# A change to a kernel

A Trainium2 kernel in raw Bass. Each change is traced through the code before it is run; then its result is given, and at the end why.

## The inputs

From the reference program:

~~~python
kernel_name = 'mk_adaln_d1_jaxref_r4_3fa73c'
~~~

The reference program's inputs, by name, type and shape:

~~~text
L0_attn_h_t: float32 [4, 1024, 256]
L0_attn_W_DQ: float32 [256, 32]
L0_attn_b_DQ: float32 [32]
L0_attn_W_UQ: float32 [32, 1024]
L0_attn_b_UQ: float32 [1024]
L0_attn_W_DKV: float32 [256, 32]
L0_attn_b_DKV: float32 [32]
L0_attn_W_UK: float32 [32, 1024]
L0_attn_b_UK: float32 [1024]
L0_attn_W_UV: float32 [32, 1024]
L0_attn_b_UV: float32 [1024]
L0_attn_W_QR: float32 [32, 256]
L0_attn_b_QR: float32 [256]
L0_attn_W_KR: float32 [256, 32]
L0_attn_b_KR: float32 [32]
L0_attn_W_O: float32 [1024, 256]
L0_attn_b_O: float32 [256]
L0_ffn_router_w: float32 [8, 256]
L0_ffn_w1: float32 [8, 256, 1024]
L0_ffn_b1: float32 [8, 1024]
L0_ffn_w2: float32 [8, 1024, 256]
L0_ffn_b2: float32 [8, 256]
L0_c: float32 [4, 256]
L0_wmod: float32 [256, 1536]
~~~

## The kernel

This version passes the check below. Parts that the changes do not touch are left out, as marked.

~~~python
from contextlib import ExitStack
import numpy as np
import concourse.bass as bass
from concourse import mybir
fp32 = mybir.dt.float32
fp16 = mybir.dt.float16
bf16 = mybir.dt.bfloat16
i32 = mybir.dt.int32
u32 = mybir.dt.uint32
ALU = mybir.AluOpType
ACT = mybir.ActivationFunctionType
AX = mybir.AxisListType
P = 128
B, S, D = 4, 1024, 256
H, DK, DC, DR = 8, 128, 32, 32
E, F = 8, 1024
N = B * S
CAP = -(-3 * N // (2 * E))
KD = D // P
ST = S // P
NT = N // P
SLOTS = E * CAP
ET = CAP // P
FT = F // P
HALF = 512
LR = DC + DR
QROWS = 3 * DC + 2
SCALE = float(DK + DR) ** -0.5
# ... lines 29 to 41 stand in the diff
            return ctx.enter_context(nc.semaphore(name))
        def sb(scope, name, shape, dt=fp32):
            return scope.enter_context(nc.sbuf_tensor(name, shape, dt))
        def ps(scope, name, shape, dt=fp32):
            return scope.enter_context(nc.psum_tensor(name, shape, dt))
        ident = sb(ctx, "ident", [P, P])
# ... lines 48 to 50 left out
        mod = sb(ctx, "mod", [P, B, 4, D])
        GA, SB_, CB, GB = range(4)
# ... lines 53 to 55 left out
        b1T = cols[:, 0:64].rearrange("p (e f) -> p e f", e=E)
        rwT = cols[:, 64:80].rearrange("p (e k) -> p k e", e=E)
        rev = sb(ctx, "rev", [P, E])
        first_slot = sb(ctx, "first_slot", [P, E])
# ... lines 60 to 66 stand in the diff
        def wait_apart(eng, *waits):
            waits = [(sm, value if isinstance(value, int) else eng.compute_val(value)) for sm, value in waits]
            eng.wait_ge(const_v, 1)
            for sm, value in waits:
                eng.wait_ge(sm, value)
        inner = ExitStack()
        KA = sb(inner, "KA", [P, N], fp16)
# ... lines 74 to 76 left out
        VV = sb(inner, "VV", [P, NT, VP], fp16)
        GQ = sb(inner, "GQ", [QROWS, H, P], fp16)
        mz = sb(inner, "mz", [P, ST, LR + 1], fp16)
        one = ExitStack()
# ... lines 81 to 92 left out
        iota_i = sb(one, "iota_i", [P, 2 * E + 1], i32)
        silc = sb(one, "silc", [P, B, KD])
        silrep = sb(one, "silrep", [P, B, KD, P])
        bvrep = sb(one, "bvrep", [P, H, P])
        onesrow = sb(one, "onesrow", [1, P])
        shiftT = sb(one, "shiftT", [P, 4, B])
# ... lines 99 to 105 stand in the diff
        rstd = sb(one, "rstd", [P, ST])
        xn = sb(one, "xn", [P, ST, D])
        hT = sb(one, "hT", [P, KD, S])
# ... lines 109 to 121 left out
        const_p = sem("const_p")
# ... lines 123 to 143 left out
        with nc.Block() as block:
            @block.sync
            def _(sp):
                def load(dst, src, sm):
                    sp.dma_start(dst, src).then_inc(sm, 16)
# ... lines 149 to 158 left out
                for r in range(2):
                    row = b_UQ.rearrange("(a n) -> a n", a=1)
# ... lines 161 to 164 left out
                load_x(1)
                load(wo[:], W_O.rearrange("(h d) n -> d h n", d=DK), wo_in)
                load(bo[:], b_O.rearrange("(a n) -> a n", a=1), wo_in)
# ... lines 168 to 177 stand in the diff
                def load(dst, src, sm):
                    ac.dma_start(dst, src).then_inc(sm, 16)
                load(rows[80:88, :], c.rearrange("b (k p) -> (b k) p", p=P), rows_in)
# ... lines 181 to 205 left out
                for b in range(B):
# ... lines 207 to 212 left out
                    nc.scalar.activation(CQ[0:3 * DC, b * S:(b + 1) * S], q_ps[0:3 * DC, :], ACT.Identity,
                                         bias=bq[:]).then_inc(hi_done, 1)
# ... lines 215 to 217 left out
            def _(pool):
                nc.gpsimd.memset(ident[:], 0.0).then_inc(const_p, 1)
                nc.gpsimd.memset(ident16[:], 0.0).then_inc(const_p, 1)
                nc.gpsimd.memset(upto16[:], 1.0).then_inc(const_p, 1)
                pool.wait_ge(const_p, 3)
                for m in (ident, ident16):
                    nc.gpsimd.affine_select(out=m[:], in_=m[:], compare_op=ALU.not_equal, fill=1.0, base=0,
                                            pattern=[[-1, P]], channel_multiplier=1).then_inc(const_p, 1)
# ... lines 226 to 232 stand in the diff
                for n, (dst, value) in enumerate(fills):
                    pool.wait_ge(const_p, 9 + n)
                    nc.gpsimd.memset(dst, value).then_inc(const_p, 1)
                pool.wait_ge(const_p, 15)
                pool.wait_ge(const_v, 2)
                for b in range(B):
                    pool.wait_ge(ln_var, b + 1)
                    nc.gpsimd.tensor_tensor(rstd[:], vare[:], minus_half[:], ALU.pow).then_inc(ln_rstd, 1)
            @block.vector
# ... lines 242 to 247 stand in the diff
                        nc.vector.bn_stats(stats[:, t, :], xs[:, b * ST + t, :]).then_inc(ln_v, 1)
                    v.wait_ge(ln_v, b * (2 * ST) + ST)
                    for t in range(ST):
                        nc.vector.bn_aggr(mv[:, t, :], stats[:, t, :]).then_inc(ln_v, 1)
                    v.wait_ge(ln_v, (b + 1) * (2 * ST))
                    nc.vector.tensor_scalar(vare[:], mv[:, :, 1], EPS, None, ALU.add).then_inc(ln_var, 1)
# ... lines 254 to 341 left out
                def turn(b):
                    for g in range(2):
                        te.wait_ge(ln_xn, b * ST + 4 * g + 4)
                        for k in range(KD):
                            n = 4 * b + 2 * g + k
                            if n >= 2:
                                te.wait_ge(hT_ready, n - 1)
                            for t in range(4):
                                last = nc.tensor.transpose(t_ps[n % 2][:, t * P:(t + 1) * P],
                                                           xn[:, 4 * g + t, k * P:(k + 1) * P], ident[:])
                            last.then_inc(xT_ready, 1)
# ... lines 353 to 435 left out
        projb = latents.enter_context(nc.sbuf_tensor("projb", [P, B, KD, D], fp32, side="right"))
        o_n = latents.enter_context(nc.sbuf_tensor("o_n", [P, NT, D], fp32, side="right"))
# ... lines 438 to 494 left out
        with nc.Block() as block:
# ... lines 496 to 607 left out
                def prepare(b):
                    nc.gpsimd.tensor_tensor(projb[:, b, :, :], proj[:],
                                            mod[:, b, GA, :].unsqueeze(1).broadcast_to([P, KD, D]), ALU.mult).then_inc(scaled, 1)
                    if b:
                        pool.wait_ge(biased, b)
                    nc.gpsimd.tensor_tensor(gbias[:], attn_bias[:], mod[:, b, GA, :], ALU.mult).then_inc(gbias_done, 1)
                    pool.wait_ge(gbias_done, b + 1)
                    nc.gpsimd.tensor_tensor(x1[:, b * ST:(b + 1) * ST, :], x1[:, b * ST:(b + 1) * ST, :],
                                            gbias[:].unsqueeze(1).broadcast_to([P, ST, D]), ALU.add).then_inc(biased, 1)
# ... lines 617 to 638 left out
            def _(v):
# ... lines 640 to 667 left out
                for p, k in slots():
# ... lines 669 to 681 left out
                        query_low(p + 3, 0)
                    if k == 0 and is_head(p + 2):
# ... lines 684 to 692 stand in the diff
        var3 = sb(three, "var3", [P, NT])
        rstd3 = sb(three, "rstd3", [P, NT])
# ... lines 695 to 703 left out
        pos = sb(three, "pos", [P, ST])
        start_of = sb(three, "start_of", [P, ST])
        kept = sb(three, "kept", [P, ST])
# ... lines 707 to 713 stand in the diff
        tr_ps = [ps(three, f"tr_ps{n}", [P, KD, P]) for n in range(2)]
        lp_ps = [ps(three, f"lp_ps{n}", [P, 2, ST, E]) for n in range(2)]
# ... lines 716 to 718 left out
        x1_done = sem("x1_done")
# ... lines 720 to 724 left out
        divided = sem("divided")
        modulated = sem("modulated")
        turned = sem("turned")
        turned_out = sem("turned_out")
        logits = sem("logits")
# ... lines 730 to 738 stand in the diff
        def rounds():
            for g in range(NG + 3):
                for j in range(GROUP):
                    yield g, j, GROUP * g + j
# ... lines 743 to 748 stand in the diff
                    ac.wait_ge(o_turned, n + 1)
                    if n >= 2:
                        ac.wait_ge(projected, n - 1)
                    nc.scalar.activation(stage[:, n % 2, :, :], oT_ps[n % 2][:], ACT.Copy).then_inc(staged, 1)
# ... lines 753 to 759 stand in the diff
                        ac.wait_ge(logits, n - 1)
                    nc.scalar.activation(hsT[:, n % 2, :, :], tr_ps[n % 2][:], ACT.Copy).then_inc(turned_out, 1)
                def exponentials(b):
                    ac.wait_ge(route, b * NROUTE + R_BELOW)
# ... lines 764 to 769 stand in the diff
                    if 0 <= n - SCALE_LAG < NT:
                        divide(n - SCALE_LAG)
                    if 0 <= n - TURN_LAG < NT:
# ... lines 773 to 778 stand in the diff
                    at = slice(g * GROUP, (g + 1) * GROUP)
                    pool.wait_ge(var3_done, g + 1)
# ... lines 781 to 789 stand in the diff
                        pool.wait_ge(modulated, n + ST)
# ... lines 791 to 796 stand in the diff
                    if 0 <= n - SCALE_LAG < NT:
# ... lines 798 to 806 stand in the diff
                def residual(n):
                    v.wait_ge(projected, n + 1)
                    V.tensor_tensor(x1[:, n, :], a_ps[n % 2][:, 0:D], x1[:, n, :], ALU.add).then_inc(x1_done, 1)
                def spread(n):
                    v.wait_ge(x1_done, n + 1)
                    V.bn_stats(st3[:, n, :], x1[:, n, :]).then_inc(stat3, 1)
                def moments(n):
                    v.wait_ge(stat3, n + 1)
                    V.bn_aggr(mv3[:, n, :], st3[:, n, :]).then_inc(mean3, 1)
                def variances(g):
                    at = slice(g * GROUP, (g + 1) * GROUP)
                    v.wait_ge(mean3, (g + 1) * GROUP)
# ... lines 819 to 825 stand in the diff
                rev_w = rev[:].unsqueeze(1).broadcast_to([P, ST, E])
                first_w = first_slot[:].unsqueeze(1).broadcast_to([P, ST, E])
                def choose(b):
                    lg_ps = lp_ps[b % 2][:, 0, :, :]
                    at = b * NROUTE
# ... lines 831 to 848 left out
                def place(b):
                    at = b * NROUTE + 7
                    tiles = slice(b * ST, (b + 1) * ST)
# ... lines 852 to 855 left out
                    V.tensor_reduce(pos[:], picked[:], AX.X, ALU.add).then_inc(route, 1)
                    v.wait_ge(route, at + 2)
                    if b:
                        V.tensor_tensor(earlier[:], earlier[:], seen[:], ALU.add).then_inc(route, 1)
                    else:
# ... lines 861 to 880 stand in the diff
                    if 0 < n <= NT:
                        moments(n - 1)
# ... lines 883 to 886 left out
                        spread(n)
                    if j == 1 and routed_at(g) is not None:
# ... lines 889 to 894 stand in the diff
                def turn_heads(n):
                    if n >= 2:
                        te.wait_ge(staged, n - 1)
                    for k in range(KD):
                        last = nc.tensor.transpose(oT_ps[n % 2][:, k, :], o_n[:, n, k * P:(k + 1) * P], ident[:])
                    last.then_inc(o_turned, 1)
                def project(n):
# ... lines 902 to 904 left out
                    for a in range(KD):
                        last = mm(a_ps[n % 2][:, 0:D], stage[:, n % 2, a, :], projb[:, n // ST, a, :], start=a == 0, stop=a == KD - 1)
                    last.then_inc(projected, 1)
                def turn(n):
                    te.wait_ge(modulated, n + 1)
                    if n >= 2:
                        te.wait_ge(turned_out, n - 1)
                    for k in range(KD):
                        last = nc.tensor.transpose(tr_ps[n % 2][:, k, :], hs[:, n, k * P:(k + 1) * P], ident[:])
                    last.then_inc(turned, 1)
# ... lines 915 to 934 left out
                for g, j, n in rounds():
# ... lines 936 to 941 left out
                    if 0 <= n - TURN_LAG < NT:
                        turn(n - TURN_LAG)
                    if j == 2 and routed_at(g) is not None:
# ... lines 945 to 1192 stand in the diff
def kernel(**inputs):
    import concourse.bacc as bacc
# ... lines 1195 to 1205 left out
~~~

## The check

Each version is built for the chip and then run in the instruction-level simulator with its race detector on. The run must end, and the outputs must be finite and agree with the reference within bounds. A version can fail by a data race, a semaphore race, a deadlock, NaN or inf, wrong values, a read of memory that it has not written, or a refusal by the build. The simulator fills memory that was never written with NaN and refuses most reads of bytes that still belong to an earlier tile. The race detector takes semaphore waits and drains, with what follows from them, as order. Queue order serves between TensorE's matmuls and transposes, except in the row-tile case below; on another engine it does not order a compute instruction's write after an earlier compute instruction's read, whatever the distance. It also counts as data races, when nothing orders them, two engines on one PSUM bank and 32-partition quadrant, reads included; two matmuls from different row tiles of one tiling mode into one bank and quadrant; and two Pool instructions in which different Q7 cores both read or both write the same 16 partitions, the cores being counted from each operand's start partition. A wait on an engine's compute instruction covers its earlier compute instructions. Most reads of SBUF or PSUM bytes last written under another tensor's name are refused, padding included.

## Change 1, to the kernel above

~~~diff
--- before.py
+++ after.py
@@ -29,13 +29,17 @@
 EPS = 1e-5
 VC = 2 * DC + 1
 VP = 2 * DC + 2
+ROW = D + 4
+NOBODY = 1 << 20
 QRING = 3
 def adaln_block(nc, h_t, W_DQ, b_DQ, W_UQ, b_UQ, W_DKV, b_DKV, W_UK, b_UK, W_UV, b_UV, W_QR, b_QR,
                 W_KR, b_KR, W_O, b_O, router_w, w1, b1, w2, b2, c, wmod, out):
     x_tiles = h_t.rearrange("b (t p) d -> p (b t) d", p=P)
     out_tiles = out.rearrange("b (t p) d -> p (b t) d", p=P)
-    xbuf = nc.dram_tensor("xbuf", [SLOTS + P, D], fp32).ap()
-    ybuf = nc.dram_tensor("ybuf", [SLOTS, D], fp32).ap()
+    xbuf = nc.dram_tensor("xbuf", [SLOTS + P, ROW], fp32).ap()
+    tbuf = nc.dram_tensor("tbuf", [N, 2 * D], fp32).ap()
+    tbuf_tiles = tbuf.rearrange("(t p) d -> p t d", p=P)
+    out_rows = out.rearrange("b s d -> (b s) d")
     ctx = ExitStack()
     with ctx:
         def sem(name):
@@ -60,7 +64,6 @@
         trash = sb(ctx, "trash", [P, 1])
         minus_half = sb(ctx, "minus_half", [P, ST])
         x1 = sb(ctx, "x1", [P, NT, D])
-        slot_of = sb(ctx, "slot_of", [P, NT], u32)
         gate_of = sb(ctx, "gate_of", [P, NT])
         zeroed = sem("zeroed")
         const_v = sem("const_v")
@@ -99,7 +102,7 @@
         uqT = sb(one, "uqT", [P, H, P])
         ukvT = sb(one, "ukvT", [P, H, 2 * DC])
         G = sb(one, "G", [QROWS, H, P])
-        zeros = sb(one, "zeros", [P, 7 * D])
+        zeros = sb(one, "zeros", [P, 7, ROW])
         stats = sb(one, "stats", [P, ST, 6])
         mv = sb(one, "mv", [P, ST, 2])
         vare = sb(one, "vare", [P, ST])
@@ -168,10 +171,10 @@
                 load(wm[:, :, 2 * D:6 * D], wm_k[:, :, 2 * D:6 * D], gates_in)
                 load_x(2)
                 load_x(3)
-                sp.wait_ge(const_v, 1)
+                sp.wait_ge(const_v, 3)
                 for n in range((SLOTS + P) // (7 * P)):
                     sp.dma_start(xbuf[n * 7 * P:(n + 1) * 7 * P, :].rearrange("(p r) d -> p (r d)", p=P),
-                                 zeros[:]).then_inc(zeroed, 16)
+                                 zeros[:].rearrange("p r d -> p (r d)")).then_inc(zeroed, 16)
                 sp.wait_ge(zeroed, 16 * ((SLOTS + P) // (7 * P)))
             @block.scalar
             def _(ac):
@@ -226,7 +229,7 @@
                 nc.gpsimd.affine_select(out=upto16[:], in_=upto16[:], compare_op=ALU.is_ge, fill=0.0, base=0,
                                         pattern=[[1, P]], channel_multiplier=-1).then_inc(const_p, 1)
                 nc.gpsimd.iota(iota_i[:, 0:E], pattern=[[-1, E]], base=E, channel_multiplier=0).then_inc(const_p, 1)
-                nc.gpsimd.iota(iota_i[:, E:2 * E], pattern=[[CAP, E]], base=0, channel_multiplier=0).then_inc(const_p, 1)
+                nc.gpsimd.iota(iota_i[:, E:2 * E], pattern=[[CAP, E]], base=-1, channel_multiplier=0).then_inc(const_p, 1)
                 nc.gpsimd.iota(iota_i[:, 2 * E:2 * E + 1], pattern=[[0, 1]], base=SLOTS, channel_multiplier=1).then_inc(const_p, 1)
                 fills = ((ones16[:], 1.0), (onesrow[:], 1.0), (mz[:], 0.0), (VV[:, :, 2 * DC:VP], 1.0),
                          (KB[LR:LR + 1, :], -1.0), (CQ[3 * DC:QROWS, :], 1.0))
@@ -242,6 +245,8 @@
             def _(v):
                 nc.vector.memset(zeros[:], 0.0).then_inc(const_v, 1)
                 nc.vector.memset(minus_half[:], -0.5).then_inc(const_v, 1)
+                v.wait_ge(const_v, 2)
+                nc.vector.memset(zeros[:].bitcast(i32)[:, :, D:D + 1], NOBODY).then_inc(const_v, 1)
                 def spread(b):
                     v.wait_ge(x_in[b], 16)
                     for t in range(ST):
@@ -684,9 +689,25 @@
                         query_low(p + 2, 1)
                 add_halves(HEADS - 1)
         inner.close()
+        four = ExitStack()
+        w1f = sb(four, "w1f", [P, KD, F])
+        w2f = sb(four, "w2f", [P, FT, D])
+        w1h = sb(four, "w1h", [P, 2, KD, F], fp16)
+        w1l = sb(four, "w1l", [P, 2, KD, F], fp16)
+        w2h = sb(four, "w2h", [P, 2, FT, D], fp16)
+        w2l = sb(four, "w2l", [P, 2, FT, D], fp16)
+        w1_e = w1.rearrange("e (k p) f -> e p k f", p=P)
+        w2_e = w2.rearrange("e (f p) d -> e p f d", p=P)
+        w_in = sem("w_in")
+        w_high = sem("w_high")
+        w_low = sem("w_low")
+        tokens_out = sem("tokens_out")
+        gates_out = [sem(f"gates_out{n}") for n in range(2)]
+        scattered = sem("scattered")
         three = ExitStack()
         stage = sb(three, "stage", [P, 2, KD, P])
-        hs = sb(three, "hs", [P, NT, D])
+        hs = sb(three, "hs", [P, NT, ROW])
+        gb_row = sb(three, "gb_row", [P, 2, ST, D])
         hsT = sb(three, "hsT", [P, 2, KD, P])
         st3 = sb(three, "st3", [P, NT, 6])
         mv3 = sb(three, "mv3", [P, NT, 2])
@@ -707,7 +728,6 @@
         slot_f = sb(three, "slot_f", [P, ST])
         moved = sb(three, "moved", [P, ST])
         total = sb(three, "total", [P, ST])
-        recip = sb(three, "recip", [P, ST])
         to_slot = sb(three, "to_slot", [P, NT], u32)
         oT_ps = [ps(three, f"oT_ps{n}", [P, KD, P]) for n in range(2)]
         a_ps = [ps(three, f"a_ps{n}", [P, HALF]) for n in range(2)]
@@ -730,9 +750,10 @@
         exps3 = sem("exps3")
         route = sem("route")
         pos_ready = sem("pos_ready")
-        scattered = sem("scattered")
-        NROUTE = 20
-        R_BELOW, R_ONEHOT, R_TOTAL, R_SLOTS = 2, 5, 15, 18
+        numbered = sem("numbered")
+        weighted = sem("weighted")
+        NROUTE = 17
+        R_BELOW, R_ONEHOT, R_TOTAL, R_GATE, R_SLOTS = 2, 5, 14, 16, 17
         GROUP = 4
         NG = NT // GROUP
         SCALE_LAG, TURN_LAG, SCATTER_LAG = 6, 8, 20
@@ -743,6 +764,24 @@
         def routed_at(g):
             return g // 2 - 2 if g % 2 == 0 and g >= 4 else None
         with nc.Block() as block:
+            @block.sync
+            def _(sp):
+                sp.dma_start(w1f[:], w1_e[0]).then_inc(w_in, 16)
+                sp.dma_start(w2f[:], w2_e[0]).then_inc(w_in, 16)
+                for b in range(B):
+                    tiles = slice(b * ST, (b + 1) * ST)
+                    sp.wait_ge(x1_done, (b + 1) * ST)
+                    sp.dma_start(out_tiles[:, tiles, :], x1[:, tiles, :]).then_inc(tokens_out, 16)
+                    sp.dma_start(tbuf_tiles[:, tiles, 0:D], x1[:, tiles, :]).then_inc(tokens_out, 16)
+                    if b:
+                        sp.wait_ge(weighted, b * ST)
+                        sp.dma_start(tbuf_tiles[:, (b - 1) * ST:b * ST, D:2 * D], gb_row[:, (b - 1) % 2, :, :]).then_inc(gates_out[(b - 1) % 2], 16)
+                sp.wait_ge(weighted, B * ST)
+                sp.dma_start(tbuf_tiles[:, (B - 1) * ST:B * ST, D:2 * D], gb_row[:, (B - 1) % 2, :, :]).then_inc(gates_out[(B - 1) % 2], 16)
+                sp.wait_ge(w_high, 2)
+                sp.wait_ge(w_low, 2)
+                sp.dma_start(w1f[:], w1_e[1]).then_inc(w_in, 16)
+                sp.dma_start(w2f[:], w2_e[1]).then_inc(w_in, 16)
             @block.scalar
             def _(ac):
                 def stage_heads(n):
@@ -753,7 +792,7 @@
                 def divide(n):
                     ac.wait_ge(rstd3_done, n // GROUP + 1)
                     ac.wait_ge(centred, n + 1)
-                    nc.scalar.activation(hs[:, n, :], hs[:, n, :], ACT.Copy, scale=rstd3[:, n:n + 1]).then_inc(divided, 1)
+                    nc.scalar.activation(hs[:, n, 0:D], hs[:, n, 0:D], ACT.Copy, scale=rstd3[:, n:n + 1]).then_inc(divided, 1)
                 def take_turned(n):
                     ac.wait_ge(turned, n + 1)
                     if n >= 2:
@@ -764,6 +803,13 @@
                     if b:
                         ac.wait_ge(route, (b - 1) * NROUTE + R_TOTAL)
                     nc.scalar.activation(ex[:], below[:], ACT.Exp).then_inc(exps3, 1)
+                def weight(n):
+                    b = n // ST
+                    ac.wait_ge(route, b * NROUTE + R_GATE)
+                    if b >= 2:
+                        ac.wait_ge(gates_out[b % 2], 16)
+                    nc.scalar.activation(gb_row[:, b % 2, n % ST, :], mod[:, b, GB, :], ACT.Copy,
+                                         scale=gate_of[:, n:n + 1]).then_inc(weighted, 1)
                 for g, j, n in rounds():
                     if n < NT:
                         stage_heads(n)
@@ -773,6 +819,13 @@
                         take_turned(n - TURN_LAG)
                     if j == 1 and routed_at(g) is not None:
                         exponentials(routed_at(g))
+                    if n - SCATTER_LAG >= 0:
+                        weight(n - SCATTER_LAG)
+                for n in range(NT + 3 * GROUP - SCATTER_LAG, NT):
+                    weight(n)
+                ac.wait_ge(w_in, 32)
+                nc.scalar.activation(w1h[:, 0], w1f[:], ACT.Copy).then_inc(w_high, 1)
+                nc.scalar.activation(w2h[:, 0], w2f[:], ACT.Copy).then_inc(w_high, 1)
             @block.gpsimd
             def _(pool):
                 def power(g):
@@ -781,9 +834,10 @@
                     nc.gpsimd.tensor_tensor(rstd3[:, at], var3[:, at], minus_half[:, 0:GROUP], ALU.pow).then_inc(rstd3_done, 1)
                 def modulate(n):
                     pool.wait_ge(divided, n + 1)
-                    nc.gpsimd.tensor_tensor(hs[:, n, :], hs[:, n, :], mod[:, n // ST, SB_, :], ALU.add).then_inc(modulated, 1)
+                    nc.gpsimd.tensor_tensor(hs[:, n, 0:D], hs[:, n, 0:D], mod[:, n // ST, SB_, :], ALU.add).then_inc(modulated, 1)
                 def scatter(n):
                     if n == 0:
+                        pool.wait_ge(numbered, 2)
                         pool.wait_ge(zeroed, 16 * ((SLOTS + P) // (7 * P)))
                     if n % ST == 0:
                         pool.wait_ge(route, n // ST * NROUTE + R_SLOTS)
@@ -791,6 +845,9 @@
                     nc.gpsimd.indirect_dma_start(
                         out=xbuf, out_offset=bass.IndirectOffsetOnAxis(ap=to_slot[:, n:n + 1], axis=0),
                         in_=hs[:, n, :], in_offset=None).then_inc(scattered, 16)
+                nc.gpsimd.memset(hs[:, :, D:ROW], 0.0).then_inc(numbered, 1)
+                pool.wait_ge(numbered, 1)
+                nc.gpsimd.iota(hs[:].bitcast(i32)[:, :, D], pattern=[[P, NT]], base=0, channel_multiplier=1).then_inc(numbered, 1)
                 for g, j, n in rounds():
                     if j == 0 and 0 < g <= NG:
                         power(g - 1)
@@ -798,9 +855,8 @@
                         modulate(n - SCALE_LAG)
                     if 0 <= n - SCATTER_LAG:
                         scatter(n - SCATTER_LAG)
-                for n in range(NG * GROUP + 3 * GROUP - SCATTER_LAG, NT):
+                for n in range(NT + 3 * GROUP - SCATTER_LAG, NT):
                     scatter(n)
-                pool.wait_ge(scattered, 16 * NT)
             @block.vector
             def _(v):
                 V = nc.vector
@@ -819,7 +875,7 @@
                     V.tensor_scalar(var3[:, at], mv3[:, at, 1], EPS, None, ALU.add).then_inc(var3_done, 1)
                 def centre(n):
                     v.wait_ge(mean3, n + 1)
-                    V.scalar_tensor_tensor(hs[:, n, :], x1[:, n, :], mv3[:, n, 0:1], mod[:, n // ST, CB, :],
+                    V.scalar_tensor_tensor(hs[:, n, 0:D], x1[:, n, :], mv3[:, n, 0:1], mod[:, n // ST, CB, :],
                                            ALU.subtract, ALU.mult).then_inc(centred, 1)
                 def wide(ap):
                     return ap.unsqueeze(2).broadcast_to([P, ST, E])
@@ -861,20 +917,15 @@
                         V.tensor_copy(earlier[:], seen[:]).then_inc(route, 1)
                     v.wait_ge(route, at + 3)
                     V.tensor_scalar(kept[:], pos[:], float(CAP), None, ALU.is_le).then_inc(route, 1)
-                    V.tensor_scalar(moved[:], pos[:], float(CAP), -1.0, ALU.min, ALU.add).then_inc(route, 1)
-                    v.wait_ge(route, at + 6)
-                    V.tensor_tensor(slot_f[:], moved[:], start_of[:], ALU.add).then_inc(route, 1)
+                    V.tensor_tensor(slot_f[:], pos[:], start_of[:], ALU.add).then_inc(route, 1)
                     v.wait_ge(exps3, b + 1)
                     V.tensor_reduce(total[:], ex[:], AX.X, ALU.add).then_inc(route, 1)
+                    v.wait_ge(route, at + 6)
+                    V.scalar_tensor_tensor(moved[:], slot_f[:], trash[:], kept[:], ALU.subtract, ALU.mult).then_inc(route, 1)
                     v.wait_ge(route, at + 7)
-                    V.scalar_tensor_tensor(moved[:], slot_f[:], trash[:], kept[:], ALU.subtract, ALU.mult).then_inc(route, 1)
-                    V.tensor_copy(slot_of[:, tiles], slot_f[:]).then_inc(route, 1)
-                    v.wait_ge(route, at + 9)
+                    V.reciprocal(gate_of[:, tiles], total[:]).then_inc(route, 1)
+                    v.wait_ge(route, at + 8)
                     V.tensor_scalar(to_slot[:, tiles], moved[:], trash[:], None, ALU.add).then_inc(route, 1)
-                    v.wait_ge(route, at + 8)
-                    V.reciprocal(recip[:], total[:]).then_inc(route, 1)
-                    v.wait_ge(route, at + 12)
-                    V.tensor_tensor(gate_of[:, tiles], recip[:], kept[:], ALU.mult).then_inc(route, 1)
                 for g, j, n in rounds():
                     if n < NT:
                         residual(n)
@@ -889,6 +940,10 @@
                         choose(routed_at(g))
                     if j == 3 and routed_at(g) is not None:
                         place(routed_at(g))
+                v.wait_ge(w_high, 1)
+                V.tensor_tensor(w1l[:, 0], w1f[:], w1h[:, 0], ALU.subtract).then_inc(w_low, 1)
+                v.wait_ge(w_high, 2)
+                V.tensor_tensor(w2l[:, 0], w2f[:], w2h[:, 0], ALU.subtract).then_inc(w_low, 1)
             @block.tensor
             def _(te):
                 mm = nc.tensor.matmul
@@ -945,248 +1000,230 @@
                         positions(routed_at(g))
         three.close()
         latents.close()
-        four = ExitStack()
-        w1f = sb(four, "w1f", [P, 2, KD, F])
-        w2f = sb(four, "w2f", [P, 2, FT, D])
-        w1h = sb(four, "w1h", [P, 2, KD, F], fp16)
-        w1l = sb(four, "w1l", [P, 2, KD, F], fp16)
-        w2h = sb(four, "w2h", [P, 2, FT, D], fp16)
-        w2l = sb(four, "w2l", [P, 2, FT, D], fp16)
         b2w = sb(four, "b2w", [P, 2, D])
-        b1c = sb(four, "b1c", [P, 2, FT])
-        xb = sb(four, "xb", [P, 2, ET, D])
+        xb = sb(four, "xb", [P, 2, ET, ROW])
         xh = sb(four, "xh", [P, 2, KD * CAP], fp16)
         xl = sb(four, "xl", [P, 2, KD * CAP], fp16)
-        act_f = sb(four, "act_f", [P, 2, CAP])
+        act_f = sb(four, "act_f", [P, 3, CAP])
         act_h = sb(four, "act_h", [P, FT, CAP], fp16)
         act_l = sb(four, "act_l", [P, FT, CAP], fp16)
-        yo = sb(four, "yo", [P, 2, ET, D])
+        tb = sb(four, "tb", [P, ET, 2 * D])
+        yo = sb(four, "yo", [P, ET, D])
         NW = CAP // 2
+        TURNS = KD * ET // 4
         xt_ps = [ps(four, f"xt_ps{n}", [P, HALF]) for n in range(2)]
         g_ps4 = [ps(four, f"g_ps{n}", [P, 2, HALF]) for n in range(2)]
         y_ps = [ps(four, f"y_ps{n}", [P, HALF]) for n in range(2)]
-        w_in = [sem(f"w_in{n}") for n in range(2)]
         b2_in = [sem(f"b2_in{n}") for n in range(2)]
-        split_w = sem("split_w")
-        split_v = sem("split_v")
+        xb_in = [sem(f"xb_in{n}") for n in range(2)]
         xt_ready = sem("xt_ready")
         xh_done = sem("xh_done")
         xl_done = sem("xl_done")
         up_ready = sem("up_ready")
         gelu_done = sem("gelu_done")
-        act_split = sem("act_split")
+        act_high = sem("act_high")
+        act_low = sem("act_low")
         y_ready = sem("y_ready")
-        y_out = sem("y_out")
-        y_stored = sem("y_stored")
-        w1_e = w1.rearrange("e (k p) f -> e p k f", p=P)
-        w2_e = w2.rearrange("e (f p) d -> e p f d", p=P)
+        y_based = sem("y_based")
+        y_gated = sem("y_gated")
+        y_whole = sem("y_whole")
+        gathered = sem("gathered")
+        returned = [sem(f"returned{s}") for s in range(ET)]
+        tb_clear = sem("tb_clear")
         xb_e = xbuf[0:SLOTS, :].rearrange("(e s p) d -> e p s d", p=P, s=ET)
-        yb_e = ybuf.rearrange("(e s p) d -> e p s d", p=P, s=ET)
-        R3, E8, S6 = (0, 1, 2), tuple(range(FT)), tuple(range(ET))
-        def past(t, u, events, k):
-            return 2 * len(events) * t + ((u + 1) * len(events) + events.index(k) + 1)
-        def experts(body, eng):
-            with eng.Fori(0, E // 2 - 1) as t:
-                for u in range(2):
-                    body(t, u, True)
-            body(E // 2 - 1, 0, True)
-            body(E // 2 - 1, 1, False)
         with nc.Block() as block:
             @block.sync
             def _(sp):
-                def load(e, u):
-                    one_e = lambda a: (a[bass.ds(e, 1)] if not isinstance(e, int) else a[e:e + 1]).rearrange("a p k f -> p (a k) f")
-                    sp.dma_start(xb[:, u, :, :], one_e(xb_e)).then_inc(w_in[u], 16)
-                    sp.dma_start(w1f[:, u, :, :], one_e(w1_e)).then_inc(w_in[u], 16)
-                    sp.dma_start(w2f[:, u, :, :], one_e(w2_e)).then_inc(w_in[u], 16)
-                def load_b2(e, u):
-                    row = b2[bass.ds(e, 1), :] if not isinstance(e, int) else b2[e:e + 1, :]
-                    sp.dma_start(b2w[:, u, :], row.broadcast_to([P, D])).then_inc(b2_in[u], 16)
-                def store(t, u):
-                    e = 2 * t + u
-                    sp.wait_ge(y_out, past(t, u, S6, 5))
-                    dst = (yb_e[bass.ds(e, 1)] if not isinstance(e, int) else yb_e[e:e + 1]).rearrange("a p k f -> p (a k) f")
-                    sp.dma_start(dst, yo[:, u, :, :]).then_inc(y_stored, 16)
-                sp.sem_inc(y_stored, 1)
-                for u in range(2):
-                    load(u, u)
-                    load_b2(u, u)
-                with sp.Fori(0, E // 2 - 1) as t:
-                    for u in range(2):
-                        wait_apart(sp, (split_w, past(t, u, R3, 2)))
-                        sp.wait_ge(split_v, past(t, u, (0, 1), 1))
-                        sp.wait_ge(xt_ready, past(t, u, R3, 2))
-                        load(2 * t + 2 + u, u)
-                        store(t, u)
-                        load_b2(2 * t + 2 + u, u)
-                for u in range(2):
-                    store(E // 2 - 1, u)
-                sp.wait_ge(y_stored, 16 * E + 1)
+                def rows_of(e):
+                    if e >= 2:
+                        sp.wait_ge(xt_ready, TURNS * (e - 1))
+                        for s in range(ET):
+                            sp.wait_ge(returned[s], 16 * (e - 1))
+                    sp.dma_start(xb[:, e % 2, :, :], xb_e[e]).then_inc(xb_in[e % 2], 16)
+                def offset_of(e):
+                    if e >= 2:
+                        sp.wait_ge(y_based, ET * (e - 1))
+                    sp.dma_start(b2w[:, e % 2, :], b2[e:e + 1, :].broadcast_to([P, D])).then_inc(b2_in[e % 2], 16)
+                def weights_of(e):
+                    sp.wait_ge(w_high, 2 * e)
+                    sp.wait_ge(w_low, 2 * e)
+                    sp.dma_start(w1f[:], w1_e[e]).then_inc(w_in, 16)
+                    sp.dma_start(w2f[:], w2_e[e]).then_inc(w_in, 16)
+                sp.wait_ge(scattered, 16 * NT)
+                for e in range(E):
+                    rows_of(e)
+                    offset_of(e)
+                    if e >= 1 and e + 1 < E:
+                        weights_of(e + 1)
+                for s in range(ET):
+                    sp.wait_ge(returned[s], 16 * E)
             @block.gpsimd
             def _(pool):
-                def split(t, u):
-                    t_, u_ = (t, u) if u < 2 else (t + 1, u - 2)
-                    wait_apart(pool, (y_ready, past(t, u - 2, S6, 5)), (w_in[u % 2], 48 * (t_ + 1)))
-                    nc.gpsimd.tensor_scalar(w1h[:, u % 2], w1f[:, u % 2], 1.0, 1.0, ALU.mult, ALU.mult).then_inc(split_w, 1)
-                    nc.gpsimd.tensor_scalar(w2h[:, u % 2], w2f[:, u % 2], 1.0, 1.0, ALU.mult, ALU.mult).then_inc(split_w, 1)
-                    pool.wait_ge(split_w, past(t, u, R3, 1))
-                    nc.gpsimd.tensor_tensor(w2l[:, u % 2], w2f[:, u % 2], w2h[:, u % 2], ALU.subtract).then_inc(split_w, 1)
-                pool.sem_inc(split_w, 3)
-                split(0, 0)
-                def body(t, u, more):
-                    if more:
-                        split(t, u + 1)
-                experts(body, pool)
+                def who(e, s):
+                    return xb[:, e % 2, s, D:D + 1].bitcast(u32)
+                def fetch(e, s):
+                    if e:
+                        pool.wait_ge(y_whole, ET * (e - 1) + s + 1)
+                    nc.gpsimd.indirect_dma_start(
+                        out=tb[:, s, :], out_offset=None, in_=tbuf,
+                        in_offset=bass.IndirectOffsetOnAxis(ap=who(e, s), axis=0),
+                        bounds_check=N - 1, oob_is_err=False).then_inc(gathered, 16)
+                def send(e, s):
+                    pool.wait_ge(y_whole, ET * e + s + 1)
+                    nc.gpsimd.indirect_dma_start(
+                        out=out_rows, out_offset=bass.IndirectOffsetOnAxis(ap=who(e, s), axis=0),
+                        in_=yo[:, s, :], in_offset=None,
+                        bounds_check=N - 1, oob_is_err=False).then_inc(returned[s], 16)
+                nc.gpsimd.memset(tb[:], 0.0).then_inc(tb_clear, 1)
+                pool.wait_ge(tb_clear, 1)
+                pool.wait_ge(tokens_out, 16 * 2 * B)
+                for n in range(2):
+                    pool.wait_ge(gates_out[n], 16 * B // 2)
+                for e in range(E):
+                    pool.wait_ge(xb_in[e % 2], 16 * (e // 2 + 1))
+                    for s in range(ET):
+                        fetch(e, s)
+                    for s in range(ET):
+                        send(e, s)
             @block.scalar
             def _(ac):
-                def rows_high(t, u):
-                    for r in R3:
-                        ac.wait_ge(xt_ready, past(t, u, R3, r))
-                        nc.scalar.activation(xh[:, u % 2, r * HALF:(r + 1) * HALF], xt_ps[r % 2][:], ACT.Copy).then_inc(xh_done, 1)
-                def body(t, u, more):
-                    for f in E8:
-                        ac.wait_ge(up_ready, past(t, u, E8, f))
-                        if f == 0:
-                            ac.wait_ge(split_v, past(t, u, (0, 1), 1))
-                        pu, pf = (u, f - 2) if f >= 2 else (u - 1, f + 6)
-                        ac.wait_ge(act_split, past(t, pu, tuple(range(2 * FT)), 2 * pf + 1))
-                        nc.scalar.activation(act_f[:, f % 2, :].rearrange("p (n c) -> p n c", n=2), g_ps4[f % 2][:, :, 0:NW],
-                                             ACT.Gelu, bias=b1c[:, u, f:f + 1]).then_inc(gelu_done, 1)
-                    if more:
-                        rows_high(t, u + 1)
-                for sm, n in ((xh_done, 3), (gelu_done, FT)):
-                    ac.sem_inc(sm, n)
-                rows_high(0, 0)
-                experts(body, ac)
+                def rows_high(e, r):
+                    ac.wait_ge(xt_ready, TURNS * e + r + 1)
+                    nc.scalar.activation(xh[:, e % 2, r * HALF:(r + 1) * HALF], xt_ps[(TURNS * e + r) % 2][:],
+                                         ACT.Copy).then_inc(xh_done, 1)
+                def gelu(e, f):
+                    i = FT * e + f
+                    ac.wait_ge(up_ready, i + 1)
+                    if i >= 3:
+                        ac.wait_ge(act_low, i - 2)
+                        ac.wait_ge(act_high, i - 2)
+                    nc.scalar.activation(act_f[:, i % 3, :].rearrange("p (n c) -> p n c", n=2), g_ps4[i % 2][:, :, 0:NW],
+                                         ACT.Gelu, bias=b1T[:, e, f:f + 1]).then_inc(gelu_done, 1)
+                def high(e, f):
+                    i = FT * e + f
+                    if e:
+                        ac.wait_ge(y_ready, ET * e)
+                    ac.wait_ge(gelu_done, i + 1)
+                    nc.scalar.activation(act_h[:, f, :], act_f[:, i % 3, :], ACT.Copy).then_inc(act_high, 1)
+                def weights_high(e, which):
+                    if which == 0:
+                        ac.wait_ge(w_in, 32 * (e + 1))
+                    h, w = ((w1h, w1f), (w2h, w2f))[which]
+                    nc.scalar.activation(h[:, e % 2], w[:], ACT.Copy).then_inc(w_high, 1)
+                for r in range(TURNS):
+                    rows_high(0, r)
+                gelu(0, 0)
+                for e in range(E):
+                    high(e, 0)
+                    for f in range(1, FT):
+                        gelu(e, f)
+                        high(e, f)
+                        if f in (3, 5) and e + 1 < E:
+                            weights_high(e + 1, (3, 5).index(f))
+                    if e + 1 < E:
+                        for r in range(TURNS):
+                            rows_high(e + 1, r)
+                        gelu(e + 1, 0)
             @block.vector
             def _(v):
-                def prepare(t, u):
-                    t_, u_ = (t, u) if u < 2 else (t + 1, u - 2)
-                    e = 2 * t + u
-                    v.wait_ge(split_w, past(t, u, R3, 0))
-                    nc.vector.tensor_tensor(w1l[:, u % 2], w1f[:, u % 2], w1h[:, u % 2], ALU.subtract).then_inc(split_v, 1)
-                    v.wait_ge(gelu_done, past(t, u - 2, E8, 7))
-                    src = b1T[:, bass.ds(e, 1), :] if not isinstance(e, int) else b1T[:, e:e + 1, :]
-                    nc.vector.tensor_copy(b1c[:, u % 2, :], src.rearrange("p a f -> p (a f)")).then_inc(split_v, 1)
-                def rows_low(t, u):
-                    for r in R3:
-                        v.wait_ge(xh_done, past(t, u, R3, r))
-                        at = slice(r * HALF, (r + 1) * HALF)
-                        nc.vector.tensor_tensor(xl[:, u % 2, at], xt_ps[r % 2][:], xh[:, u % 2, at], ALU.subtract).then_inc(xl_done, 1)
-                def body(t, u, more):
-                    steps = tuple(range(2 * FT))
-                    for f in E8:
-                        v.wait_ge(gelu_done, past(t, u, E8, f))
-                        nc.vector.tensor_copy(act_h[:, f, :], act_f[:, f % 2, :]).then_inc(act_split, 1)
-                        v.wait_ge(act_split, past(t, u, steps, 2 * f))
-                        nc.vector.tensor_tensor(act_l[:, f, :], act_f[:, f % 2, :], act_h[:, f, :], ALU.subtract).then_inc(act_split, 1)
-                    if more:
-                        rows_low(t, u + 1)
-                        prepare(t, u + 1)
-                    v.wait_ge(b2_in[u], 16 * (t + 1))
-                    v.wait_ge(y_stored, 32 * t + 1)
-                    for s in S6:
-                        v.wait_ge(y_ready, past(t, u, S6, s))
-                        nc.vector.tensor_tensor(yo[:, u, s, :], y_ps[s % 2][:, 0:D], b2w[:, u, :], ALU.add).then_inc(y_out, 1)
-                for sm, n in ((split_v, 2), (xl_done, 3), (act_split, 2 * FT), (y_out, ET)):
-                    v.sem_inc(sm, n)
-                rows_low(0, 0)
-                prepare(0, 0)
-                experts(body, v)
+                V = nc.vector
+                def rows_low(e, r):
+                    at = slice(r * HALF, (r + 1) * HALF)
+                    v.wait_ge(xh_done, TURNS * e + r + 1)
+                    V.tensor_tensor(xl[:, e % 2, at], xt_ps[(TURNS * e + r) % 2][:], xh[:, e % 2, at],
+                                    ALU.subtract).then_inc(xl_done, 1)
+                def low(e, f):
+                    i = FT * e + f
+                    v.wait_ge(act_high, i + 1)
+                    V.tensor_tensor(act_l[:, f, :], act_f[:, i % 3, :], act_h[:, f, :], ALU.subtract).then_inc(act_low, 1)
+                def weights_low(e, which):
+                    v.wait_ge(w_high, 2 * e + which + 1)
+                    h, w, l = ((w1h, w1f, w1l), (w2h, w2f, w2l))[which]
+                    V.tensor_tensor(l[:, e % 2], w[:], h[:, e % 2], ALU.subtract).then_inc(w_low, 1)
+                def base(e, s):
+                    i = ET * e + s
+                    if s == 0:
+                        v.wait_ge(b2_in[e % 2], 16 * (e // 2 + 1))
+                    if e:
+                        v.wait_ge(returned[s], 16 * e)
+                    v.wait_ge(y_ready, i + 1)
+                    V.tensor_tensor(yo[:, s, :], y_ps[s % 2][:, 0:D], b2w[:, e % 2, :], ALU.add).then_inc(y_based, 1)
+                def gate(e, s):
+                    i = ET * e + s
+                    if s == 0:
+                        v.wait_ge(gathered, 16 * ET * (e + 1))
+                    v.wait_ge(y_based, i + 1)
+                    V.tensor_tensor(yo[:, s, :], yo[:, s, :], tb[:, s, D:2 * D], ALU.mult).then_inc(y_gated, 1)
+                def whole(e, s):
+                    i = ET * e + s
+                    v.wait_ge(y_gated, i + 1)
+                    V.tensor_tensor(yo[:, s, :], yo[:, s, :], tb[:, s, 0:D], ALU.add).then_inc(y_whole, 1)
+                for r in range(TURNS):
+                    rows_low(0, r)
+                for e in range(E):
+                    for f in range(FT):
+                        low(e, f)
+                        if f in (4, 6) and e + 1 < E:
+                            weights_low(e + 1, (4, 6).index(f))
+                    if e + 1 < E:
+                        for r in range(TURNS):
+                            rows_low(e + 1, r)
+                    for s in range(ET):
+                        base(e, s)
+                        gate(e, s)
+                        whole(e, s)
             @block.tensor
             def _(te):
                 mm = nc.tensor.matmul
-                def turn(t, u):
-                    t_, u_ = (t, u) if u < 2 else (t + 1, u - 2)
-                    te.wait_ge(w_in[u % 2], 48 * (t_ + 1))
-                    for r in R3:
-                        pu, pr = (u, r - 2) if r >= 2 else (u - 1, r + 1 if r else 2)
-                        te.wait_ge(xl_done, past(t, u, R3, r - 2) if r >= 2 else past(t, u - 1, R3, 2))
+                def turn(e):
+                    te.wait_ge(xb_in[e % 2], 16 * (e // 2 + 1))
+                    for r in range(TURNS):
+                        i = TURNS * e + r
+                        if i >= 2:
+                            te.wait_ge(xl_done, i - 1)
                         for n in range(4 * r, 4 * r + 4):
                             k, s = n // ET, n % ET
-                            last = nc.tensor.transpose(xt_ps[r % 2][:, (n % 4) * P:(n % 4 + 1) * P],
-                                                       xb[:, u % 2, s, k * P:(k + 1) * P], ident[:])
+                            last = nc.tensor.transpose(xt_ps[i % 2][:, (n % 4) * P:(n % 4 + 1) * P],
+                                                       xb[:, e % 2, s, k * P:(k + 1) * P], ident[:])
                         last.then_inc(xt_ready, 1)
-                def body(t, u, more):
-                    te.wait_ge(xl_done, past(t, u, R3, 2))
-                    te.wait_ge(split_w, past(t, u, R3, 2))
-                    te.wait_ge(split_v, past(t, u, (0, 1), 0))
-                    for f in E8:
-                        pu, pf = (u, f - 2) if f >= 2 else (u - 1, f + 6)
-                        te.wait_ge(gelu_done, past(t, pu, E8, pf))
-                        for w, x, i in ((w1h, xh, 0), (w1h, xl, 1), (w1l, xh, 2)):
-                            for k in range(KD):
-                                for n in range(2):
-                                    last = mm(g_ps4[f % 2][:, n, 0:NW], w[:, u, k, f * P:(f + 1) * P],
-                                              x[:, u, k * CAP + n * NW:k * CAP + (n + 1) * NW],
-                                              start=i == 0 and k == 0, stop=i == 2 and k == KD - 1)
-                        last.then_inc(up_ready, 1)
-                    if more:
-                        turn(t, u + 1)
-                    for s in S6:
-                        te.wait_ge(y_out, past(t, u, S6, s - 2) if s >= 2 else past(t, u - 1, S6, s + 4))
-                        for f in E8:
-                            if s == 0:
-                                te.wait_ge(act_split, past(t, u, tuple(range(2 * FT)), 2 * f + 1))
-                            for x, w, i in ((act_h, w2h, 0), (act_h, w2l, 1), (act_l, w2h, 2)):
-                                last = mm(y_ps[s % 2][:, 0:D], x[:, f, s * P:(s + 1) * P], w[:, u, f, :],
-                                          start=i == 0 and f == 0, stop=i == 2 and f == FT - 1)
-                        last.then_inc(y_ready, 1)
-                for sm, n in ((xt_ready, 3), (up_ready, FT), (y_ready, ET)):
-                    te.sem_inc(sm, n)
-                turn(0, 0)
-                experts(body, te)
+                def up(e, f):
+                    u, i = e % 2, FT * e + f
+                    if f == 0:
+                        te.wait_ge(xl_done, TURNS * (e + 1))
+                        te.wait_ge(w_low, 2 * e + 1)
+                    if i >= 2:
+                        te.wait_ge(gelu_done, i - 1)
+                    for w, x, c in ((w1h, xh, 0), (w1h, xl, 1), (w1l, xh, 2)):
+                        for k in range(KD):
+                            for n in range(2):
+                                last = mm(g_ps4[i % 2][:, n, 0:NW], w[:, u, k, f * P:(f + 1) * P],
+                                          x[:, u, k * CAP + n * NW:k * CAP + (n + 1) * NW],
+                                          start=c == 0 and k == 0, stop=c == 2 and k == KD - 1)
+                    last.then_inc(up_ready, 1)
+                def down(e, s):
+                    u, i = e % 2, ET * e + s
+                    if s == 0:
+                        te.wait_ge(w_low, 2 * e + 2)
+                    if i >= 2:
+                        te.wait_ge(y_based, i - 1)
+                    for f in range(FT):
+                        if s == 0:
+                            te.wait_ge(act_low, FT * e + f + 1)
+                        for x, w, c in ((act_h, w2h, 0), (act_h, w2l, 1), (act_l, w2h, 2)):
+                            last = mm(y_ps[s % 2][:, 0:D], x[:, f, s * P:(s + 1) * P], w[:, u, f, :],
+                                      start=c == 0 and f == 0, stop=c == 2 and f == FT - 1)
+                    last.then_inc(y_ready, 1)
+                turn(0)
+                up(0, 0)
+                for e in range(E):
+                    for f in range(1, FT):
+                        up(e, f)
+                    if e + 1 < E:
+                        turn(e + 1)
+                        up(e + 1, 0)
+                    for s in range(ET):
+                        down(e, s)
         four.close()
-        five = ExitStack()
-        yg = sb(five, "yg", [P, 2, ST, D])
-        from_slot = sb(five, "from_slot", [P, 2, ST], u32)
-        gate = sb(five, "gate", [P, 2, ST])
-        picked_s = sem("picked_s")
-        gathered = [sem(f"gathered{n}") for n in range(2)]
-        gated = sem("gated")
-        stored = [sem(f"stored{n}") for n in range(2)]
-        with nc.Block() as block:
-            @block.gpsimd
-            def _(pool):
-                with pool.Fori(0, B // 2) as t:
-                    for u in range(2):
-                        wait_apart(pool, (picked_s, 4 * t + 2 * u + 2), (stored[u], 16 * t + 1))
-                        for n in range(ST):
-                            nc.gpsimd.indirect_dma_start(
-                                out=yg[:, u, n, :], out_offset=None, in_=ybuf,
-                                in_offset=bass.IndirectOffsetOnAxis(ap=from_slot[:, u, n:n + 1], axis=0)).then_inc(gathered[u], 16)
-            @block.vector
-            def _(v):
-                def pick(t, u):
-                    at = bass.ds((2 * t + u) * ST, ST)
-                    nc.vector.tensor_copy(from_slot[:, u, :], slot_of[:, at]).then_inc(picked_s, 1)
-                    nc.vector.tensor_copy(gate[:, u, :], gate_of[:, at]).then_inc(picked_s, 1)
-                with v.Fori(0, B // 2) as t:
-                    for u in range(2):
-                        pick(t, u)
-                    for u in range(2):
-                        v.wait_ge(gathered[u], 16 * ST * (t + 1))
-                        v.wait_ge(picked_s, 4 * t + 4)
-                        for n in range(ST):
-                            b = 2 * t + u
-                            nc.vector.scalar_tensor_tensor(yg[:, u, n, :], yg[:, u, n, :], gate[:, u, n:n + 1],
-                                                           mod[:, bass.ds(b, 1), GB, :].rearrange("p a d -> p (a d)"),
-                                                           ALU.mult, ALU.mult).then_inc(gated, 1)
-                            v.wait_ge(gated, 4 * ST * t + (2 * ST * u + 2 * n + 1))
-                            nc.vector.tensor_tensor(yg[:, u, n, :], yg[:, u, n, :],
-                                                    x1[:, bass.ds(b * ST + n, 1), :].rearrange("p a d -> p (a d)"),
-                                                    ALU.add).then_inc(gated, 1)
-            @block.sync
-            def _(sp):
-                for u in range(2):
-                    sp.sem_inc(stored[u], 1)
-                with sp.Fori(0, B // 2) as t:
-                    for u in range(2):
-                        sp.wait_ge(gated, 4 * ST * t + 2 * ST * (u + 1))
-                        sp.dma_start(out_tiles[:, bass.ds((2 * t + u) * ST, ST), :], yg[:, u, :, :]).then_inc(stored[u], 16)
-                for u in range(2):
-                    sp.wait_ge(stored[u], 16 * (B // 2) + 1)
-        five.close()
 NAMES = ["L0_attn_" + n for n in ("h_t", "W_DQ", "b_DQ", "W_UQ", "b_UQ", "W_DKV", "b_DKV", "W_UK", "b_UK", "W_UV",
                                   "b_UV", "W_QR", "b_QR", "W_KR", "b_KR", "W_O", "b_O")]
 NAMES += ["L0_ffn_router_w", "L0_ffn_w1", "L0_ffn_b1", "L0_ffn_w2", "L0_ffn_b2", "L0_c", "L0_wmod"]
~~~

### Trace

**Step 1. The hunks in order.**
- Constants: `ROW = D + 4` = 260 and `NOBODY = 1 << 20`. `xbuf` rows grow to 260, `ybuf` goes, and `tbuf` [4096, 512] and `out_rows` come.
- `slot_of` is dropped. `zeros` becomes [P, 7, 260] with `NOBODY` in column 256, and `sp` waits `const_v` 3.
- The first-slot iota has base -1.
- `four` opens before `three`: `w1f`, `w2f` single, and the four fp16 arrays. Semaphores `w_in`, `w_high`, `w_low`, `tokens_out`, `gates_out`, `scattered`.
- `hs` rows are 260 wide, and `gb_row` [P, 2, 8, 256] is new.
- Route: `NROUTE` 17, `R_TOTAL` 14, `R_GATE` 16, `R_SLOTS` 17.
- Third block: a sync program, `weight(n)`, row numbering, expert 0's weight split. `pool.wait_ge(scattered, 16 * NT)` is removed.
- The expert block is rewritten without loops; pool gathers `tbuf` and scatters to `out`. Block five is removed.

**Step 2. Empty-slot marking.** CAP = 768, SLOTS = 6144, and 6272 / 896 = 7 DMAs. The vector queue increments `const_v` twice, waits 2, then writes `NOBODY` and increments to 3. `sp.wait_ge(const_v, 3)` closes the reads of `zeros`. The value 1048576 is exact in fp32.

**Step 3. Route counts.** Old `place` ended at 20 = 7 + 13 with nine printed increments after `earlier`, so `earlier` stands at `at + 4`. New: `kept` +5, `slot_f` +6, `total` +7, `moved` +8, `gate_of` +9, `to_slot` +10. With `at` = 17b + 7 these give R_TOTAL 14, R_GATE 16, R_SLOTS 17. `moved` waits +6, the reciprocal +7, `to_slot` +8; each count covers its operands. The slot is pos + 768e - 1, with pos counted from one; dropped tokens go to `trash`. The numbers hold.

**Step 4. Row numbers.** Pool zeroes columns 256..259, waits `numbered` 1, and writes 128n + p. The row of `out_rows` for tile n, partition p is the same number. `scatter(0)` waits `numbered` 2, and `centre`, `divide` and `modulate` touch only `0:D`. No unwritten byte is scattered.

**Step 5. `weight` and the sync program: can they lock?** `place(b)` comes at round 19 + 8b, and `weight(8b)` at 20 + 8b, after `exponentials(b)` at 17 + 8b. Batch 2 waits `gates_out[0]` 16, whose DMA sync issues in its b = 1 trip after `weighted` 8. Batch 3 waits `gates_out[1]` 16, issued in the b = 2 trip after `weighted` 16. The tail covers tiles 24..31. No cycle.

**Step 6. Weight traffic.** Expert 0 raises `w_in` to 32, `w_high` and `w_low` to 2; expert 1's load follows those waits and makes 64. `weights_high(1)` waits 64, and `weights_of(2)` waits 4 and 4. The slot rewritten at expert e was last read by expert e - 1, and `ac.wait_ge(y_ready, ET * e)` in `high(e, 0)` covers those matmuls. Closed there.

**Step 7. Expert pipeline.** `TURNS` = 3. `xt_ps` is reused after `xl_done` i - 1, `g_ps4` after `gelu_done` i - 1, `y_ps` after `y_based` i - 1. `act_f` has three slots, and `gelu` waits `act_low` and `act_high` at i - 2, the reader three back. `act_l` is rewritten after `base` saw every `y_ready` of the preceding expert. `rows_of(2)` needs `returned[s]` 16, which needs expert 0's `whole`; that needs only experts 0 and 1 loaded. For e = 7 the counts are `xb_in[1]` 64 and `gathered` 768. Progress holds.

**Step 8. Gather and return.** `tb` is zeroed first, so skipped rows stay finite. Pool waits `tokens_out` 128 and both `gates_out` at 32 before the first fetch. `fetch(e, s)` waits the last `whole` on that slot; `base` waits `returned[s]` 16e before rewriting `yo`. The formula (y + b2) · gate · GB + x1 is right, and dropped tokens keep the x1 copy.

**Step 9. What does closing `three` release while DMAs still read it?** The old block ended on `scattered`; the new one ends without it, and without a wait on the last `gates_out`. Offsets from the end of `four`'s weights, in bytes per partition, following printed allocation order: `stage` 0–2048, `hs` 2048–35328, `gb_row` 35328–51712. New names: `b2w` 0–2048, `xb` 2048–14528, `xh` to 20672, `xl` to 26816, `act_f` to 36032, `act_h` 36032–48320, `act_l` 48320–60608, then `tb`.

For `hs`: sync waits `scattered` 512 before loading `xb`, and xh, xl and act follow from `xb_in`. Closed.

For `gb_row`: the third `act_f` slot, `act_h` and the start of `act_l` lie on it. Slot 1 is 43520–51712; `act_h` row 4 is 42176–43712.

**Step 10. Who waits for the last two reads of `gb_row`?** Batch 2's DMA (slot 0) and batch 3's (slot 1) bring the counters to 32. Only `pool.wait_ge(gates_out[n], 16 * B // 2)` takes 32. Scalar's own waits reached 16. In expert 0 the path to `high(0, 0)` is `xb_in`, `xt_ready`, `xh_done`, `xl_done`, `w_low`, `up_ready`, `gelu_done`; none passes through pool. Vector first hears from pool at `gathered`, after every `act_h` and `act_l` row of expert 0 is written.

Sync issues `xb` later on the same queue, and `xb_in` is waited. The Trainium skill states in its DMA page that completion is not FIFO per issuing engine and that the completion semaphore is the ordering an author has. It does grant, within one SDMA engine's queue, that a later descriptor's completion means earlier reads finished, and both transfers spread over 128 partitions, so silicon would probably return good bytes. The check counts waits and drains as order, and no wait on these two reads precedes the writes. Whether the block's end drains DMAs is not printed; the passing code's explicit `sp.wait_ge(zeroed, …)` at a block end suggests that it does not.

**Step 11. Space.** The third block holds about 193,000 bytes of printed large arrays against about 212,800; the small rest should fit. PSUM stays at eight banks in both blocks.

**Step 12. Weighing.** Values, counts and progress hold. The open place is scalar's writes of `act_f` and `act_h` over `gb_row`, still being read by the last gate DMAs with no wait between. The forecast is a data race, with a pass left possible if queue order of sync's DMAs or the block end is taken as order.

Verdict before the run: it fails with a data race (chance of passing: 42 in 100).

### Result

The version passed the check. It also gave the right result on a Trainium2 chip.

## Why change 1 passed

A near version failed with a semaphore race:

~~~text
SemaphoreRace: Activation (I-12792) waits for semaphore $157 gates_out >= 16, which can be met by SP (I-12459) (incremented it to 16) and also by SP (I-12464) (incremented it to 32): on hardware the wait may pass after either.
~~~

From that version to this one (the hunks that bear on the fault; 6 others are left out):

~~~diff
--- before.py
+++ after.py
@@ -703,5 +703,5 @@
         w_low = sem("w_low")
         tokens_out = sem("tokens_out")
-        gates_out = sem("gates_out")
+        gates_out = [sem(f"gates_out{n}") for n in range(2)]
         scattered = sem("scattered")
         three = ExitStack()
@@ -776,7 +776,7 @@
                     if b:
                         sp.wait_ge(weighted, b * ST)
-                        sp.dma_start(tbuf_tiles[:, (b - 1) * ST:b * ST, D:2 * D], gb_row[:, (b - 1) % 2, :, :]).then_inc(gates_out, 16)
+                        sp.dma_start(tbuf_tiles[:, (b - 1) * ST:b * ST, D:2 * D], gb_row[:, (b - 1) % 2, :, :]).then_inc(gates_out[(b - 1) % 2], 16)
                 sp.wait_ge(weighted, B * ST)
-                sp.dma_start(tbuf_tiles[:, (B - 1) * ST:B * ST, D:2 * D], gb_row[:, (B - 1) % 2, :, :]).then_inc(gates_out, 16)
+                sp.dma_start(tbuf_tiles[:, (B - 1) * ST:B * ST, D:2 * D], gb_row[:, (B - 1) % 2, :, :]).then_inc(gates_out[(B - 1) % 2], 16)
                 sp.wait_ge(w_high, 2)
                 sp.wait_ge(w_low, 2)
@@ -808,5 +808,5 @@
                     ac.wait_ge(route, b * NROUTE + R_GATE)
                     if b >= 2:
-                        ac.wait_ge(gates_out, 16 * (b - 1))
+                        ac.wait_ge(gates_out[b % 2], 16)
                     nc.scalar.activation(gb_row[:, b % 2, n % ST, :], mod[:, b, GB, :], ACT.Copy,
                                          scale=gate_of[:, n:n + 1]).then_inc(weighted, 1)
@@ -1072,11 +1074,12 @@
                         out=out_rows, out_offset=bass.IndirectOffsetOnAxis(ap=who(e, s), axis=0),
                         in_=yo[:, s, :], in_offset=None,
-                        bounds_check=N - 1, oob_is_err=False).then_inc(returned, 16)
+                        bounds_check=N - 1, oob_is_err=False).then_inc(returned[s], 16)
                 nc.gpsimd.memset(tb[:], 0.0).then_inc(tb_clear, 1)
                 pool.wait_ge(tb_clear, 1)
                 pool.wait_ge(tokens_out, 16 * 2 * B)
-                pool.wait_ge(gates_out, 16 * B)
+                for n in range(2):
+                    pool.wait_ge(gates_out[n], 16 * B // 2)
                 for e in range(E):
-                    pool.wait_ge(xb_in, 16 * (e + 1))
+                    pool.wait_ge(xb_in[e % 2], 16 * (e // 2 + 1))
                     for s in range(ET):
                         fetch(e, s)
~~~

The easiest place to break is the reuse of the two-deep `gb_row`: batch 2 rewrites slot 0, which batch 0's DMA reads. The line that keeps it right is `ac.wait_ge(gates_out[b % 2], 16)`.

The near version had one `gates_out`. Its message says that the wait for 16 could be met by SP I-12459 (to 16) or I-12464 (to 32); these are likely the DMAs of batches 0 and 1. Batch 1's DMA needs, after `x1_done` 24, only `weighted` 16, which scalar gives before batch 2's wait, so both may be in flight. The message decides the case; the Trainium skill's DMA page adds that two DMAs sharing a semaphore can fill a count before the first has finished.

With two semaphores, only batch 0's DMA can bring `gates_out[0]` to 16. Batch 2's DMA waits for `weighted` 24, which comes after scalar has passed that wait eight times. Slot 1 repeats this with batches 1 and 3. Pool's wait for 32 on each takes the full count.

The later reuse of these bytes by `act_f`, `act_h` and `act_l` comes after `te.wait_ge(xb_in[e % 2], ...)`. The `xb` DMA is issued by SP after every gate DMA, on the same queue. Both transfers spread over 128 partitions, and within one SDMA engine's queue a later descriptor's completion means that earlier reads finished; that is likely what ordered it here; the block's end is not printed.

The trace in hindsight. Step 10 went wrong: "no wait on these two reads precedes the writes". It applied "waits and drains as order" but did not weigh the words "with what follows from them" in the same rule of the check. All of expert 0's writes over `gb_row` follow `xb_in`, and SP issued the gate DMAs earlier on the same queue, with both transfers spread over 128 partitions, so the wait on `xb_in` likely covers their reads too; the run reported no race there.

For the chip, step 10 itself had the DMA page's guarantee that a later completion on one engine's queue means earlier reads are finished; both transfers have 128 partitions outermost. It drew the right conclusion for silicon from this, and then rested its verdict on the check alone. Its inference from `sp.wait_ge(zeroed, ...)` about the block's end was a guess.

Step 5 quoted the `gates_out` waits and asked only about a lock. It never asked which DMAs could meet 16, the question on which the near version failed. Running `weighted` 8, 16, 24 and 32 against those waits would have shown that the split semaphores are sound.

The byte offsets in step 9 and the route counts in step 3 recount correctly.

To carry over. When a two-slot buffer is drained by DMAs, list every DMA on the waited semaphore that may be in flight at a partial wait and check that each one that the wait does not count is ordered after the wait or after the increments that it counts. Before calling later reuse a race, see whether a wait on a later DMA of the same issuer already covers the read; on the chip that needs the later DMA to run on every SDMA engine that the earlier one uses.
